# A change to a kernel

A Trainium2 kernel in raw Bass for eight cores. Each change is traced through the code before it is run; then its result is given, and at the end why.

## The inputs

From the reference program:

~~~python
kernel_name = 'mk_xattn_ffn_d2_seqx_r4_7e9017'
~~~

The reference program's inputs, by name, type and shape, before any split over the cores:

~~~text
x: float32 [16, 512, 256]
ctx_1024: float32 [16, 64, 256]
mask_Bx1xSxS2_fk0: float32 [16, 1, 512, 64]
mask_Bx1xSxS2_ik1: int32 [16, 1, 512, 64]
L0_xattn_Wq: float32 [256, 256]
L0_xattn_bq: float32 [256]
L0_xattn_Wk: float32 [256, 256]
L0_xattn_bk: float32 [256]
L0_xattn_Wv: float32 [256, 256]
L0_xattn_bv: float32 [256]
L0_xattn_Wo: float32 [256, 256]
L0_xattn_bo: float32 [256]
L0_ffn_w_gate: float32 [768, 256]
L0_ffn_w_up: float32 [768, 256]
L0_ffn_w_down: float32 [256, 768]
L1_xattn_Wo: float32 [256, 256]
L1_xattn_bo: float32 [256]
L1_ffn_gate_w: float32 [16, 256]
L1_ffn_e_bias: float32 [16]
L1_ffn_gate_proj: float32 [16, 128, 256]
L1_ffn_up_proj: float32 [16, 128, 256]
L1_ffn_down_proj: float32 [16, 256, 128]
L1_ffn_shared_gate_w: float32 [128, 256]
L1_ffn_shared_up_w: float32 [128, 256]
L1_ffn_shared_down_w: float32 [256, 128]
~~~

## The kernel

This version passes the check below. Parts that the changes do not touch are left out, as marked.

~~~python
import math
from contextlib import ExitStack
import concourse.bass as bass
from concourse import mybir
P = 128
F32, F16, BF16 = mybir.dt.float32, mybir.dt.float16, mybir.dt.bfloat16
I32, I16, U16, U32 = mybir.dt.int32, mybir.dt.int16, mybir.dt.uint16, mybir.dt.uint32
ALU, ACT, AX = mybir.AluOpType, mybir.ActivationFunctionType, mybir.AxisListType
RMAX = bass.bass_isa.ReduceOp.max
B, S, D = 16, 512, 256
CORES = 8
OWN = B // CORES
NT_OWN = OWN * S // P
KEYS, HEADS, HD = 64, 16, 16
NT = B * S // P
TPB = S // P
KC = D // P
# ... lines 18 to 27 left out
WS = 64.0
# ... lines 29 to 34 left out
def bc(ap, axis, n):
    a = ap.unsqueeze(axis)
    shape = list(a.shape)
    shape[axis] = n
    return a.to_broadcast(shape)
# ... lines 40 to 64 left out
    def sb(self, name, shape, dt):
        return self.ctx.enter_context(self.nc.sbuf_tensor(f"{self.name}_{name}", shape, dt))
# ... lines 67 to 109 left out
        self.words, self.at = words, 0
    def take(self, dt, *shape):
        size = math.prod(shape) * (2 if dt in (F32, I32) else 1)
        part = self.words[:, self.at:self.at + size]
        self.at += size
        assert self.at <= self.words.shape[1]
        names = "abcdef"[:len(shape)]
        part = part if dt == F16 else part.bitcast(dt)
        return part.rearrange(f"p ({' '.join(names)}) -> p {' '.join(names)}", **dict(zip(names, shape)))
def first_attention(nc, g, io, kbd, spare, wq, wo):
    HT, QP, SC, PT, OT, OUT = 1, 2, 4, 5, 6, 7
    SCALE = 0.25 / (WS * WS)
    SHARP = -ABSENT
    PAIR = 2
    N, COLS = NT // PAIR, PAIR * P
    MASKS = 4
    LOADS = (0, 1, 2, 4, 6, 10, 16)
    HALF = B // 2
    VB = 4
    EARLY = 2
    STATS = (slice(0, 2 * TPB), slice(2 * TPB, 6 * TPB), slice(6 * TPB, NT))
    BN_AT = {2: 4, 3: 4, 4: 8, 5: 7, 6: 7, 7: 7, 8: 7, 9: 6, 10: 6}
    SPREAD_MID = tuple(range(SC, SC + 2 * KC))
    SPREAD_LATE = tuple(range(SC + 2 * KC, SC + 6 * KC))
    keys_of = kbd.rearrange("p a b m h k -> p a b m (h k)")
    late = Region(spare.words[:, spare.at:])
    ctx_t = spare.take(F32, KC, B * KEYS)
    heads_out = late.take(F32, 2, KC, COLS)
    o_parts = late.take(F16, 2, 2, KC, COLS)
    w_raw = spare.take(F32, 4, KC, D)
    ctx_parts = spare.take(F16, 2, KC, B * KEYS)
    wkv = spare.take(F16, 2, 2, KC, D)
    inverse = spare.take(F32, KC, COLS)
    targets = [wkv[:, 0], wkv[:, 1], wq, wo]
# ... lines 144 to 149 stand in the diff
        bias = st.sb("bias", [P, D], F32)
        parity = st.sb("parity", [P, 2], F32)
        ident_ws = st.sb("ident_ws", [P, P], F32)
        normed = st.sb("normed", [P, 2, PAIR, D], F32)
        h_parts = st.sb("h_parts", [P, 2, 2, KC, COLS], F16)
        q_parts = st.sb("q_parts", [P, 2, 2, KC, COLS], F16)
        probs = st.sb("probs", [P, 2, PAIR, HEADS, KEYS], F32)
        row_max = st.sb("row_max", [P, 2, PAIR, HEADS], F32)
        probs_t = st.sb("probs_t", [P, PAIR, PAIRS, P], F32)
        mask = st.sb("mask", [P, MASKS, PAIR, KEYS], F32)
        ctx_loaded = [st.sem(f"ctx_loaded{c}") for c in range(2)]
        w_loaded = [st.sem(f"w_loaded{n}") for n in range(4)]
        x_loaded = [st.sem(f"x_loaded{n}") for n in range(len(LOADS) - 1)]
        mask_loaded = [st.sem(f"mask_loaded{n}") for n in range(MASKS)]
        loaded = {k: st.sem(f"loaded_{k}") for k in ("columns", "value_bias", "bias")}
        s = {k: st.sem(k) for k in (
            "tables", "head_tables", "cleared", "value_bias",
            "ctx_hi", "ctx_lo", "w_hi", "w_lo", "k_product", "k_hi", "k_lo", "kbd", "kbd_early_lo", "v_product", "v_stored",
# ... lines 168 to 173 stand in the diff
        ps_y = ps[:, 0, :].rearrange("p (t d) -> p t d", t=PAIR)
        ps_s = ps[:, 1:3, :].rearrange("p a (h k) -> p (a h) k", k=KEYS)
        ps_p = ps[:, 3:5, :].rearrange("p a (r q) -> p (a r) q", q=P)
        ps_o = ps[:, 5, :].rearrange("p (k n) -> p k n", k=KC)
        ps_d = ps[:, 6, :].rearrange("p (k n) -> p k n", k=KC)
        ps_q = ps[:, 7, :].rearrange("p (k n) -> p k n", k=KC)
        k_bank = [[1, 2], [5, 6]]
        v_bank = [3, 4, 5, 6]
        def live(n, lag):
            return 0 <= n - lag < N
        def key_cols(c):
            return slice(c * HALF * KEYS, (c + 1) * HALF * KEYS)
        with nc.Block() as block:
            @block.sync
            def _(sp):
                ctx = io["ctx_T"].rearrange("(k p) n -> p k n", p=P)
                weights = [io[f"L0_xattn_{name}"].rearrange("(k p) n -> p k n", p=P) for name in ("Wk", "Wv", "Wq", "Wo")]
                by_pair = io["mask0"].rearrange("(u t p) k -> u p t k", t=PAIR, p=P)
                def load_x(b):
                    sp.dma_start(g.res[:, TPB * b:TPB * (b + 1), :], io["x"][b].rearrange("(t p) d -> p t d", p=P)).then_inc(x_loaded[sum(b >= first for first in LOADS) - 1], 16)
                def load_mask(u):
                    sp.dma_start(mask[:, u % MASKS], by_pair[u]).then_inc(mask_loaded[u % MASKS], 16)
                def spill(c):
                    sp.wait_ge(s["residual"], 2 * (c + 1))
                    sp.dma_start(io["x1_spill"][:, c], g.res[:, c * TPB:(c + 1) * TPB, :]).then_inc(s["stored"], 16)
                sp.dma_start(ctx_t[:, :, key_cols(0)], ctx[:, :, key_cols(0)]).then_inc(ctx_loaded[0], 16)
                sp.dma_start(w_raw[:, 0], weights[0]).then_inc(w_loaded[0], 16)
                load_x(0)
                load_x(1)
                sp.dma_start(w_raw[:, 2], weights[2]).then_inc(w_loaded[2], 16)
                sp.dma_start(w_raw[:, 1], weights[1]).then_inc(w_loaded[1], 16)
                sp.dma_start(ctx_t[:, :, key_cols(1)], ctx[:, :, key_cols(1)]).then_inc(ctx_loaded[1], 16)
                load_mask(0)
                load_mask(1)
                load_x(2)
                load_x(3)
                sp.dma_start(w_raw[:, 3], weights[3]).then_inc(w_loaded[3], 16)
                sp.dma_start(bias[:, :], io["L0_xattn_bo"].rearrange("(a n) -> a n", a=1).to_broadcast([bias.shape[0], D])).then_inc(loaded["bias"], 16)
                load_mask(2)
                load_mask(3)
                for b in range(4, B):
                    load_x(b)
                for u in range(MASKS, N):
                    sp.wait_ge(s["masked"], PAIR * (u - MASKS + 1))
                    load_mask(u)
                    if u - MASKS in (OUT + 2, OUT + 4):
                        spill((u - MASKS - OUT) // 2 - 1)
                sp.wait_ge(s["stored"], 16 * OWN)
            @block.gpsimd
            def _(pool):
                nc.gpsimd.memset(g.ident32[:, :], 0.0).then_inc(s["tables"], 1)
                nc.gpsimd.memset(g.row_head[:, :, :], 1.0).then_inc(s["tables"], 1)
                pool.wait_ge(s["tables"], 2)
                nc.gpsimd.affine_select(out=g.ident32[:, :], in_=g.ident32[:, :], compare_op=ALU.not_equal,
                                        fill=1.0, base=0, pattern=[[-1, P]], channel_multiplier=1).then_inc(s["tables"], 1)
                nc.gpsimd.affine_select(out=g.row_head[:, :, :], in_=g.row_head[:, :, :], compare_op=ALU.is_ge,
                                        fill=0.0, base=0, pattern=[[-HD, HPP], [0, KEYS]],
                                        channel_multiplier=1).then_inc(s["tables"], 1)
                pool.wait_ge(s["tables"], 4)
                nc.gpsimd.affine_select(out=g.row_head[:, :, :], in_=g.row_head[:, :, :], compare_op=ALU.is_ge,
                                        fill=0.0, base=HD - 1, pattern=[[HD, HPP], [0, KEYS]],
                                        channel_multiplier=-1).then_inc(s["tables"], 1)
                nc.gpsimd.memset(g.ones_rows[:, :], 1.0).then_inc(s["cleared"], 1)
# ... lines 237 to 242 stand in the diff
                    nc.gpsimd.memset(parity[rows, e:e + 1], 1.0 / WS).then_inc(s["cleared"], 1)
                    nc.gpsimd.memset(ones_pair[rows, HD * e:HD * (e + 1)], 1.0).then_inc(s["cleared"], 1)
# ... lines 245 to 250 stand in the diff
                            v = probs[:, u % 2, t]
                            pool.wait_ge(s["max"], PAIR * u + t + 1)
                            nc.gpsimd.tensor_tensor(v, bc(row_max[:, u % 2, t], 2, KEYS), v, ALU.subtract).then_inc(s["shifted"], 1)
                        if live(n, OT) and t == 0:
                            u = n - OT
                            pool.wait_ge(s["o_hi"], u + 1)
                            nc.gpsimd.tensor_tensor(o_parts[:, u % 2, 1], heads_out[:, u % 2], o_parts[:, u % 2, 0], ALU.subtract).then_inc(s["o_lo"], 1)
                    if live(n, SC):
                        u = n - SC
                        pool.wait_ge(s["normed"], u + 1)
                        rows = g.res[:, PAIR * u:PAIR * (u + 1), :]
                        nc.gpsimd.tensor_tensor(rows, rows, bc(bias[:, :], 1, PAIR), ALU.add).then_inc(s["biased"], 1)
            @block.tensor
            def _(pe):
                def keys(c, h):
                    for k in range(KC):
                        for i, (a, b) in enumerate(PASSES):
                            last = nc.tensor.matmul(ps[:, k_bank[c][h], :], wkv[:, 0, a, k, P * h:P * (h + 1)],
                                                    ctx_parts[:, b, k, key_cols(c)],
                                                    start=(k == 0 and i == 0), stop=(k == KC - 1 and i == 2))
                    last.then_inc(s["k_product"], 1)
                def values(v):
                    def out(e, j, count):
                        return ps[KEYS * e:KEYS * (e + 1), v_bank[v], P * j:P * (j + count)]
                    def heads(row, e):
                        return row.rearrange("c (p e d) -> c e p d", e=2, d=HD)[:, e]
                    for i in range(2):
                        for e in range(2):
                            nc.tensor.matmul(out(e, 0, VB), g.ones_rows[:, 0:KEYS], bc(heads(g.bias_rows[:, i], e), 1, VB), start=(i == 0), stop=False)
                    for j in range(VB):
                        cols = slice(KEYS * (VB * v + j), KEYS * (VB * v + j + 1))
                        for k in range(KC):
# ... lines 283 to 311 left out
                def weigh(u):
# ... lines 313 to 317 left out
                    for m in range(KC):
                        for bank in (ps_d, ps_o):
                            for j in range(PAIRS // KC):
                                pair, rows = PAIRS // KC * m + j, slice(2 * HD * j, 2 * HD * (j + 1))
                                left = ones_pair[:, :] if bank is ps_d else vbd[:, PAIR * u // TPB, pair]
# ... lines 323 to 402 left out
            def _(act):
# ... lines 404 to 406 left out
                def contexts(c):
                    act.wait_ge(ctx_loaded[c], 16)
                    nc.scalar.copy(ctx_parts[:, 0, :, key_cols(c)], ctx_t[:, :, key_cols(c)]).then_inc(s["ctx_hi"], 1)
# ... lines 410 to 413 left out
                                             bias=key_bias[:, h:h + 1]).then_inc(s["k_hi"], 1)
                def spread(part, h, batches, heads):
                    for head in heads:
                        last = nc.scalar.activation(kbd[:, part, batches, h, head, :],
                                                    k_parts[:, part, h].rearrange("p (b k) -> p b k", k=KEYS)[:, batches], ACT.Copy,
                                                    scale=g.head_col[:, head:head + 1])
                    last.then_inc(s["kbd"], 1)
                def store_values(v):
                    act.wait_ge(s["v_product"], v + 1)
                    for e in range(2):
                        out = vbd[:, VB * v:VB * (v + 1), :, HD * e:HD * (e + 1)]
                        last = nc.scalar.activation(out, ps[:, v_bank[v], :].rearrange("p (b a d) -> p b a d", b=VB, d=HD), ACT.Copy,
                                                    scale=parity[:, e:e + 1])
                    last.then_inc(s["v_stored"], 1)
                def copy_out(u, t):
                    tile = PAIR * u + t
                    if u:
                        act.wait_ge(s["av"], u)
                    for half in range(2):
                        pairs = slice(PAIRS // 2 * half, PAIRS // 2 * (half + 1))
                        act.wait_ge(s["p_t"], 2 * tile + half + 1)
                        nc.scalar.copy(probs_t[:, t, pairs], ps_p[:, pairs]).then_inc(s["p_t_out"], 1)
                def exponent(u, t):
                    act.wait_ge(s["shifted"], PAIR * u + t + 1)
                    nc.scalar.activation(probs[:, u % 2, t], probs[:, u % 2, t], ACT.Exp, scale=SHARP).then_inc(s["exp"], 1)
                def query_hi(u):
                    act.wait_ge(s["q"], u + 1)
                    if u >= 2:
                        act.wait_ge(s["scores"], PAIR * (u - 1))
                    for m in range(KC):
                        last = nc.scalar.activation(q_parts[:, u % 2, 0, m], ps_q[:, m], ACT.Identity, bias=g.query_bias[:, m:m + 1])
                    last.then_inc(s["q_hi"], 1)
# ... lines 446 to 452 stand in the diff
                act.wait_ge(s["head_tables"], 2)
                keys(0)
                for h in range(KC):
                    act.wait_ge(s["k_hi"], h + 1)
                    spread(0, h, slice(0, EARLY), range(HPG))
                for n in range(N + OUT):
                    if live(n, OUT):
                        u = n - OUT
                        act.wait_ge(s["projected"], u + 1)
                        nc.scalar.activation(g.res[:, PAIR * u:PAIR * (u + 1), :], ps_y[:, :, :], ACT.Copy, scale=1.0 / WS).then_inc(s["residual"], 1)
                    if live(n, OT):
                        u = n - OT
# ... lines 465 to 473 stand in the diff
                        copy_out(n - PT, 1)
                    if live(n, OT):
                        u = n - OT
                        act.wait_ge(s["heads"], u + 1)
                        if u >= 2:
                            act.wait_ge(s["projected"], u - 1)
                        nc.scalar.copy(o_parts[:, u % 2, 0], heads_out[:, u % 2]).then_inc(s["o_hi"], 1)
                    if live(n, QP):
                        query_hi(n - QP)
                    if live(n, HT):
                        u = n - HT
                        act.wait_ge(s["h_t"], u + 1)
                        if u >= 2:
                            act.wait_ge(s["q"], u - 1)
                        nc.scalar.copy(h_parts[:, u % 2, 0], ps_h[:, :, :]).then_inc(s["h_hi"], 1)
                    if n == 1:
                        split(1)
                        contexts(1)
                    if live(n, SC):
                        exponent(n - SC, 0)
                    if live(n, SC):
                        exponent(n - SC, 1)
                    if live(n, 0):
                        u = n
                        act.wait_ge(s["stats"], 1 + (u >= STATS[1].start // PAIR) + (u >= STATS[2].start // PAIR))
                        if u >= 2:
                            act.wait_ge(s["h_t"], u - 1)
                        for t in range(PAIR):
                            tile = PAIR * u + t
                            last = nc.scalar.activation(normed[:, u % 2, t], g.res[:, tile, :], ACT.Identity, bias=g.shift[:, tile:tile + 1],
                                                        scale=g.rstd[:, tile:tile + 1])
                        last.then_inc(s["normed"], 1)
# ... lines 506 to 526 left out
            def _(dve):
# ... lines 528 to 549 left out
                def mask_and_fill(u, t):
# ... lines 551 to 557 left out
                    nc.vector.scalar_tensor_tensor(v, ps_s[:, :, :], -SCALE / ABSENT, bc(mask[:, u % MASKS, t], 1, HEADS), ALU.mult,
# ... lines 559 to 567 left out
                def normalise(u):
                    dve.wait_ge(s["recip"], u + 1)
                    if u >= 2:
                        dve.wait_ge(s["o_lo"], u - 1)
                    nc.vector.tensor_tensor(heads_out[:, u % 2], ps_o[:, :, :], inverse[:, :, :], ALU.mult).then_inc(s["heads"], 1)
# ... lines 573 to 596 left out
                for h in range(KC):
                    dve.wait_ge(s["k_lo"], h + 1)
                    low = bc(k_parts[:, 1, h, 0:EARLY * KEYS].rearrange("p (b k) -> p b k", b=EARLY), 2, HPG)
                    nc.vector.tensor_tensor(kbd[:, 1, 0:EARLY, h], low, bc(g.head_mask[:, :, :], 1, EARLY), ALU.mult).then_inc(s["kbd_early_lo"], 1)
                for n in range(N + OUT):
# ... lines 602 to 605 left out
                    if live(n, OT):
                        normalise(n - OT)
# ... lines 608 to 662 left out
def dequantise(nc, chain, raw, ratio, w_int, block_max, block_step, block_inv, done):
# ... lines 664 to 667 left out
    chain(nc.vector.tensor_tensor(w_int[:, :].rearrange("p (b q) -> p b q", q=QB), blocks, bc(block_inv[:, :], 2, QB), ALU.mult))
    chain(nc.vector.tensor_scalar(block_step[:, :], block_step[:, :], WS, None, ALU.mult))
    nc.vector.tensor_tensor(ratio.rearrange("p (b q) -> p b q", q=QB), w_int[:, :].rearrange("p (b q) -> p b q", q=QB),
                            bc(block_step[:, :], 2, QB), ALU.mult).then_inc(done, 1)
# ... lines 672 to 675 left out
        at = FF * which + P * (2 * pair + e)
# ... lines 677 to 700 left out
def ffn_in(nc, g, io, w_gu, w_d, scratch, x, own_gate, own_up):
# ... lines 702 to 704 left out
    at = 4 * WCOLS
# ... lines 706 to 722 left out
    with Stage(nc, "ffn_in") as st:
# ... lines 724 to 781 left out
        with nc.Block() as block:
# ... lines 783 to 842 left out
            def _(pe):
# ... lines 844 to 904 left out
                        pe.wait_ge(s["unit_kept"], n - SLOTS + 1)
                    project_in(nc, g, w_gu, which, pair, n % SLOTS, cand_parts, UP_COLS if which else GATE_COLS).then_inc(s["unit"], 1)
                    if n == 0:
                        pe.wait_ge(s["own_rounded"], 1)
                        turn_rows(own_int[:, 0], s["own_t"])
                    if n == PAIR_I:
                        pe.wait_ge(s["own_rounded"], 2)
                        pe.wait_ge(s["own_lo"], 1)
                        turn_rows(own_int[:, 1], s["own_t"])
                for n in range(2 * OWN_UNITS):
                    unit, which = n // 2, n % 2
                    c, pair = divmod(unit, PAIR_I)
                    if n < SLOTS:
                        pe.wait_ge(s["unit_kept"], n + SLOTS + 1)
                    else:
                        pe.wait_ge(s["own_up"] if (n - SLOTS) % 2 else s["own_gate"], (n - SLOTS) // 2 + 1)
                    pe.wait_ge(s["own_lo"], c + 1)
                    project_in(nc, g, w_gu, which, pair, n % SLOTS, own_parts, slice(S * c, S * (c + 1))).then_inc(s["own_unit"], 1)
                pe.wait_ge(s["decided"], 1)
                wanted = pe.value_load(fall_back[0:1, 0:1], min_val=0, max_val=1)
                with pe.If(wanted > 0):
                    visit = 0
                    for n in range(len(FULL)):
                        step, c, which, pair = FULL[n]
                        if fresh(n):
                            visit += 1
                            pe.wait_ge(f["rounded"], visit)
                            if visit > 1:
                                pe.wait_ge(f["h_lo"], visit - 1)
                            turn_rows(full_int, f["h_t"])
                            pe.wait_ge(f["h_lo"], visit)
                        if n >= 2:
                            pe.wait_ge(f[FREED[n - 2][0]], FREED[n - 2][1])
# ... lines 938 to 946 stand in the diff
                    for q in range(KC):
                        act.wait_ge(s["w_t"], KC * t + q + 1)
                        nc.scalar.copy(w_gu[:, 0, q, FF * t:FF * (t + 1)], ps16[KC * t + q][:, 0:FF]).then_inc(s["w_stored"], 1)
                def halve(n):
                    act.wait_ge(s["h_t"], n + 1)
                    if n >= 2:
                        act.wait_ge(s["product"], STEP * (n - 1))
                    nc.scalar.copy(h16[:, n % 2].rearrange("p k j q -> p (k j q)"), g.psum[:, 6 + n % 2, :]).then_inc(s["h16"], 1)
                halve(0)
                for n in range(STEPS):
                    for j in range(STEP):
                        u = STEP * n + j
                        act.wait_ge(s["product"], u + 1)
                        if n >= 2:
                            act.wait_ge(s["fold1"], n - 1)
                        banks = g.psum[:, 3 * j:3 * j + 3, :].rearrange("p b n -> p (b n)")
                        nc.scalar.activation(x[:, n % 2, j, GATE:UP + 1, :].rearrange("p m n -> p (m n)"), banks, ACT.Abs,
                                             scale=1.0 / WS)
                        nc.scalar.activation(x[:, n % 2, j, GATED], banks[:, 0:FF], ACT.Silu, scale=1.0 / WS).then_inc(s["silu"], 1)
                        if j == 0 and n + 1 < STEPS:
                            halve(n + 1)
                    if n == 0:
                        act.wait_ge(s["dequantised"], 3)
                        nc.scalar.copy(w_parts[:, 2, 0], ratio[:, 2]).then_inc(s["w_hi"], 1)
                for n in range(4):
                    t, q = divmod(n, KC)
                    act.wait_ge(s["w_t"], 4 + n + 1)
                    nc.scalar.copy(w_gu[:, 1, q, FF * t:FF * (t + 1)], ps16[n][:, 0:FF]).then_inc(s["w_stored"], 1)
                for part in range(2):
                    for q in range(2):
                        act.wait_ge(s["w_t"], 8 + 2 * part + q + 1)
                        nc.scalar.copy(w_d[:, part, 3 * q:3 * q + 3, :].rearrange("p i d -> p (i d)"),
                                       ps16[4 * (1 - part) + q][:, 0:FF]).then_inc(s["w_stored"], 1)
                def integers(out, of, done):
# ... lines 981 to 987 stand in the diff
                integers(cand[:, :, :], cand[:, :, :], s["rounded"])
                for c in range(OWN):
                    integers(own_int[:, c], g.res[:, c * TPB:(c + 1) * TPB, :], s["own_rounded"])
                    if c == 0:
                        act.wait_ge(s["cand_t"], 1)
                        high_part(cand_parts[:, 0], s["cand_hi"])
                def keep(n):
                    slot = 2 * (n % SLOTS)
                    pairs = slice(2 * (n % PAIR_I), 2 * (n % PAIR_I) + 2)
                    act.wait_ge(s["unit"], n + 1)
                    if n < PAIR_I:
                        nc.scalar.copy(cand_gate[:, pairs], g.psum[:, slot:slot + 2, 0:3 * P]).then_inc(s["unit_kept"], 1)
                    else:
                        nc.scalar.copy(cand_up[:, pairs], g.psum[:, slot:slot + 2, 0:2 * P]).then_inc(s["unit_kept"], 1)
                keep(0)
                act.wait_ge(s["own_t"], 1)
                high_part(own_parts[:, 0, :, 0:S], s["own_hi"])
                for n in range(1, 2 * PAIR_I):
                    keep(n)
                    if n == PAIR_I:
                        act.wait_ge(s["own_t"], 2)
# ... lines 1009 to 1015 stand in the diff
                    act.wait_ge(s["own_unit"], 2 * unit + 1)
                    nc.scalar.activation(own_gate[:, unit], g.psum[:, slot:slot + 2, :], ACT.Identity, scale=col(g, K_G)).then_inc(s["own_gate"], 1)
                def own_sigs(unit):
                    act.wait_ge(s["own_gate"], unit + 1)
                    if unit:
                        act.wait_ge(s["own_sig_int"], unit)
                    nc.scalar.activation(own_sig[:, :, :], own_gate[:, unit], ACT.Sigmoid, scale=col(g, S_G)).then_inc(s["own_sig"], 1)
                    act.wait_ge(s["own_sig"], unit + 1)
                    nc.scalar.activation(own_sig_int[:, unit], own_sig[:, :, :], ACT.Copy, scale=65536.0).then_inc(s["own_sig_int"], 1)
                for n, cols in enumerate((slice(P, 2 * P), slice(2 * P, 3 * P))):
                    nc.scalar.activation(gate_int[:, n], cand_gate[:, :, cols], ACT.Identity, scale=col(g, K_G)).then_inc(s["cand_gate"], 1)
                    if n == 0:
                        own_gates(0)
                    act.wait_ge(s["cand_gate"], n + 1)
                    if n:
                        act.wait_ge(s["cand_sig_int"], n)
                    nc.scalar.activation(cand_gate[:, :, 0:P], gate_int[:, n], ACT.Sigmoid, scale=col(g, S_G)).then_inc(s["cand_sig"], 1)
                    act.wait_ge(s["cand_sig"], n + 1)
                    nc.scalar.activation(sig_int[:, n], cand_gate[:, :, 0:P], ACT.Copy, scale=65536.0).then_inc(s["cand_sig_int"], 1)
                for unit in range(OWN_UNITS):
                    if unit:
                        own_gates(unit)
                    own_sigs(unit)
                act.wait_ge(s["decided"], 1)
                wanted = act.value_load(fall_back[0:1, 0:1], min_val=0, max_val=1)
                with act.If(wanted > 0):
                    visit = 0
                    gates = 0
                    for n in range(len(FULL)):
                        step, c, which, pair = FULL[n]
                        unit = PAIR_I * c + pair
                        if fresh(n):
# ... lines 1048 to 1063 left out
                        nc.scalar.activation(place, g.psum[:, slot:slot + 2, :], ACT.Identity, scale=col(g, K_G)).then_inc(f["gate_int"], 1)
                        act.wait_ge(f["gate_int"], gates)
                        nc.scalar.activation(own_sig[:, :, :], place, ACT.Sigmoid, scale=col(g, S_G)).then_inc(f["sig"], 1)
                        act.wait_ge(f["sig"], gates)
                        nc.scalar.activation(own_sig_int[:, 0], own_sig[:, :, :], ACT.Copy, scale=65536.0).then_inc(f["sig_int"], 1)
# ... lines 1069 to 1264 left out
def tail(nc, g, io, w_d, own_gate, own_up, wo, res, spare, more):
    HT, SC, EX, PT, AV, NORM, OT, OUT, RES, BN = 1, 2, 3, 4, 5, 6, 7, 8, 9, 10
# ... lines 1267 to 1294 left out
    with Stage(nc, "tail") as st:
# ... lines 1296 to 1316 left out
        earlier = st.sb("earlier", [P, GROUPS, GROUPS], F32)
# ... lines 1318 to 1330 left out
        s = {k: st.sem(k) for k in (
# ... lines 1332 to 1334 left out
            "recip", "heads", "a_t", "a_hi", "a_lo", "projected", "y", "residual",
# ... lines 1336 to 1345 left out
        def live(n, lag):
            return 0 <= n - lag < T
        def of_chunk(c):
            return slice(c * TPB, (c + 1) * TPB)
        with nc.Block() as block:
            @block.sync
            def _(sp):
# ... lines 1353 to 1363 left out
                sp.dma_start(e_bias[:, :], io["moe_e_bias"].rearrange("(a n) -> a n", a=1).to_broadcast([P, NE])).then_inc(loaded["gate"], 16)
# ... lines 1365 to 1380 left out
            def _(pool):
# ... lines 1382 to 1393 left out
                for m in range(KC):
                    keys = bc(ctx_parts[:, 1, m, :].rearrange("p (b k) -> p b k", b=OWN), 2, HPG)
                    nc.gpsimd.tensor_tensor(kbd[:, 1, :, m], keys, bc(g.head_mask[:, :, :], 1, OWN), ALU.mult).then_inc(s["kbd_lo"], 1)
# ... lines 1397 to 1417 left out
            def _(pe):
# ... lines 1419 to 1428 left out
                for n in range(T + OUT):
# ... lines 1430 to 1439 left out
                    if live(n, OT):
                        u = n - OT
# ... lines 1442 to 1447 left out
                    if live(n, SC):
# ... lines 1449 to 1455 left out
                        for e in range(2):
                            nc.tensor.matmul(ps[:, 1 + e, :], g.identb[:, :], bc(mask_fill[:, u], 1, HPP), start=True, stop=False)
# ... lines 1458 to 1528 left out
                        pe.wait_ge(s["w_lo"], x - WBUF + 1)
                    pe.wait_ge(s["r_lo"], PAIR_T * (c + 1))
                    if u >= 2:
                        pe.wait_ge(s["inner"], u - 1)
                    for q in range(2):
                        for k in range(KC):
                            at = INTER * (KC * q + k)
                            for i, (a, b) in enumerate(PASSES):
                                last = nc.tensor.matmul(ps[:, 2 * (u % 2) + q, :], w[:, x % WBUF, a, at:at + INTER],
                                                        h_t[:, b, k, c * S:(c + 1) * S],
                                                        start=(k == 0 and i == 0), stop=(k == KC - 1 and i == 2))
                    last.then_inc(s["gate_up"], 1)
                def down(u):
                    pe.wait_ge(s["lo"], u + 1)
                    if u >= 2:
                        pe.wait_ge(s["summed"], u - 1)
                    else:
                        pe.wait_ge(s["e_logits"], 2)
                    for t in range(TPB):
                        bank = ps[:, 4 + 2 * (u % 2) + t // 2, D * (t % 2):D * (t % 2 + 1)]
                        for i, (a, b) in enumerate(PASSES):
                            last = nc.tensor.matmul(bank, parts[:, u % PBUF, a, P * t:P * (t + 1)],
                                                    w[:, ORDER[u][0] % WBUF, b, 2 * KC * INTER:], start=(i == 0), stop=(i == 2))
                    last.then_inc(s["moe_down"], 1)
                turn_routed(0)
                logits(0)
                gate_up(0)
                turn_routed(1)
                logits(1)
                for u in range(1, UNITS + DOWN_LAG):
                    if u < UNITS:
                        gate_up(u)
                    if u >= DOWN_LAG:
# ... lines 1562 to 1568 stand in the diff
                def split(x):
                    act.wait_ge(raw_loaded[x % RAWBUF], 16 * (x // RAWBUF + 1))
                    if x >= WBUF:
                        act.wait_ge(s["moe_down"], LATEST[x - WBUF] + 1)
                    nc.scalar.mul(w[:, x % WBUF, 0], raw[:, x % RAWBUF], WS).then_inc(s["w_hi"], 1)
                o_high(0)
                o_high(1)
                act.wait_ge(loaded["ctx"], 16)
                nc.scalar.copy(ctx_parts[:, 0], ctx_t[:, :, :]).then_inc(s["prep_hi"], 1)
                o_high(2)
                act.wait_ge(loaded["w"], 16)
                nc.scalar.mul(wo[:, 0], w_raw[:, :, :], WS).then_inc(s["prep_hi"], 1)
                o_high(3)
                act.wait_ge(s["prep_hi"], CTX_HI)
                for m in range(KC):
                    for head in range(HPG):
                        last = nc.scalar.activation(kbd[:, 0, :, m, head, :], ctx_parts[:, 0, m, :].rearrange("p (b k) -> p b k", b=OWN), ACT.Copy,
                                                    scale=g.head_col[:, head:head + 1])
                last.then_inc(s["prep_hi"], 1)
                o_high(4)
                o_high(5)
                for x in range(WBUF):
                    split(x)
                act.wait_ge(loaded["gate"], 32)
                nc.scalar.mul(gate_parts[:, 0], gate_raw[:, :, :], WS).then_inc(s["prep_hi"], 1)
                def normalise(c, t):
                    act.wait_ge(s["stats"], OWN + c + 1)
                    if c:
                        act.wait_ge(s["r_t"], (c - 1) * PAIR_T + t // 2 + 1)
                    u = c * TPB + t
                    nc.scalar.activation(routed[:, t, :], res[:, u, :], ACT.Identity, bias=g.shift[:, u:u + 1],
                                         scale=g.rstd[:, u:u + 1]).then_inc(s["routed_act"], 1)
                for n in range(T + RES):
# ... lines 1602 to 1607 left out
                    if live(n, HT):
# ... lines 1609 to 1612 left out
                        nc.scalar.copy(h_parts[:, u % 4, 0], ps_h[:, :, :]).then_inc(s["h_hi"], 1)
                    if live(n, OT):
                        u = n - OT
# ... lines 1616 to 1618 left out
                        nc.scalar.copy(a_parts[:, u % 2, 0], ps_o[:, :, :]).then_inc(s["a_hi"], 1)
                    if live(n, 0):
# ... lines 1621 to 1624 left out
                        nc.scalar.activation(normed[:, u % 2], res[:, u, :], ACT.Identity, bias=g.shift[:, u:u + 1],
                                             scale=g.rstd[:, u:u + 1]).then_inc(s["normed"], 1)
                    if live(n, EX):
                        u = n - EX
                        act.wait_ge(s["shifted"], u + 1)
                        nc.scalar.activation(probs[:, u % 4], probs[:, u % 4], ACT.Exp, scale=1.0 / 16.0).then_inc(s["exp"], 1)
                    if live(n, PT):
                        u = n - PT
                        if u >= 2:
                            act.wait_ge(s["av"], u - 1)
                        for half in range(2):
                            pairs = slice(PAIRS // 2 * half, PAIRS // 2 * (half + 1))
                            act.wait_ge(s["p_t"], 2 * u + half + 1)
                            nc.scalar.copy(probs_t[:, u % 2, pairs], ps_p[:, pairs]).then_inc(s["p_t_out"], 1)
                    if n == RES + TPB + 2:
                        normalise(0, 2)
                        normalise(0, 3)
                def high(c):
                    for half in range(PAIR_T):
                        act.wait_ge(s["r_t"], PAIR_T * c + half + 1)
                        at = (c * TPB + 2 * half) * P
                        nc.scalar.copy(h_t[:, 0, :, at:at + 2 * P], ps_r[half].rearrange("p k t q -> p k (t q)")).then_inc(s["r_hi"], 1)
                def odds(c):
                    act.wait_ge(s["logits"], c + 1)
                    nc.scalar.activation(scores[:, of_chunk(c), :].rearrange("p t e -> p (t e)"), ps[:, 4 + c, 0:TPB * NE], ACT.Exp,
                                         scale=-1.0 / WS).then_inc(s["e_logits"], 1)
                def gate(u):
                    act.wait_ge(s["gate_up"], u + 1)
                    if u >= 2:
                        act.wait_ge(s["inner"], u - 1)
                    nc.scalar.activation(gated[:, u % 2], ps[:, 2 * (u % 2), :], ACT.Silu, scale=1.0 / WS).then_inc(s["gated"], 1)
                def high_of(u):
                    act.wait_ge(s["inner"], u + 1)
                    if u >= PBUF:
                        act.wait_ge(s["moe_down"], u - PBUF + 1)
                    nc.scalar.copy(parts[:, u % PBUF, 0], inner[:, u % 2]).then_inc(s["hi"], 1)
                high(0)
                odds(0)
                normalise(1, 2)
# ... lines 1664 to 1670 stand in the diff
                    if u == LATEST[x] and WBUF <= x + 2 < EXPERTS:
                        split(x + 2)
                    high_of(u)
            @block.vector
            def _(dve):
                steps = Chain(dve, s["stat_steps"])
                def o_low(u):
                    dve.wait_ge(s["o_hi"], u + 1)
                    nc.vector.tensor_tensor(o_parts[:, u, 1], o_int[:, u], o_parts[:, u, 0], ALU.subtract).then_inc(s["o_lo"], 1)
                for u in range(OWN * PAIR_I):
                    nc.vector.scalar_tensor_tensor(o_int[:, u], own_gate[:, u], col(g, K_O), own_up[:, u], ALU.mult, ALU.mult).then_inc(s["o_int"], 1)
                    if u == 2:
                        dve.wait_ge(s["prep_hi"], CTX_HI)
                        nc.vector.tensor_tensor(ctx_parts[:, 1], ctx_t[:, :, :], ctx_parts[:, 0], ALU.subtract).then_inc(s["prep_lo"], 1)
                    if u:
                        o_low(u - 1)
                o_low(OWN * PAIR_I - 1)
                def residual(c):
                    dve.wait_ge(s["down"], c + 1)
                    dve.wait_ge(x1_loaded[c], 16)
                    nc.vector.scalar_tensor_tensor(res[:, of_chunk(c), :], ps[:, TPB * c:TPB * (c + 1), 0:D], col(g, K_OUT), x1[:, c],
                                                   ALU.mult, ALU.add).then_inc(s["x2"], 1)
                    dve.wait_ge(s["x2"], c + 1)
                    for t in range(TPB):
                        last = nc.vector.bn_stats(g.stats[:, c * TPB + t, :], res[:, c * TPB + t, :])
                    steps(last)
                    finish_tiles(nc, steps, g, of_chunk(c), s["stats"])
                residual(0)
                dve.wait_ge(loaded["bias"], 16)
                dve.wait_ge(s["cleared"], 2)
                nc.vector.tensor_scalar(g.bias_rows[0:1, 0], bias_raw[:, :], WS, None, ALU.mult).then_inc(s["bias_split"], 1)
                dve.wait_ge(s["bias_split"], 1)
                nc.vector.scalar_tensor_tensor(bias_low[:, :], bias_raw[:, :], WS, g.bias_rows[0:1, 0], ALU.mult, ALU.subtract).then_inc(s["bias_split"], 1)
# ... lines 1704 to 1716 left out
                for n in range(T + BN):
                    if live(n, NORM):
                        u = n - NORM
                        dve.wait_ge(s["av"], u + 1)
                        nc.vector.reciprocal(row_sum[:, u % 2], ps_v[:, :, HD]).then_inc(s["recip"], 1)
# ... lines 1722 to 1727 left out
                    if live(n, NORM):
                        u = n - NORM
                        dve.wait_ge(s["recip"], u + 1)
                        if u >= 2:
                            dve.wait_ge(s["a_t"], u - 1)
                        nc.vector.tensor_tensor(heads_out[:, u % 2].rearrange("p (h d) -> p h d", d=HD), ps_v[:, :, 0:HD],
                                                bc(row_sum[:, u % 2], 2, HD), ALU.mult).then_inc(s["heads"], 1)
                    if live(n, OT):
                        u = n - OT
                        dve.wait_ge(s["a_hi"], u + 1)
                        nc.vector.tensor_tensor(a_parts[:, u % 2, 1], ps_o[:, :, :], a_parts[:, u % 2, 0], ALU.subtract).then_inc(s["a_lo"], 1)
                    if live(n, SC):
# ... lines 1740 to 1745 left out
                        nc.vector.tensor_tensor(probs[:, u % 4], ps_s[:, :, :], bc(row_max[:, u % 4], 2, KEYS), ALU.subtract).then_inc(s["shifted"], 1)
# ... lines 1747 to 1764 left out
                def choices():
# ... lines 1766 to 1768 left out
                    chain(tt(choice, scores[:, :, :], bc(e_bias[:, :], 1, T), ALU.add))
# ... lines 1770 to 1772 left out
                    sums, seconds = group_sum[:, :, :], second[:, :, :]
                    tt(sums, high[:, :, :, 0], high[:, :, :, 1], ALU.min)
                    chain(tt(seconds, low[:, :, :, 0], low[:, :, :, 1], ALU.max))
                    chain(tt(seconds, seconds, sums, ALU.max))
                    chain(tt(sums, high[:, :, :, 0], high[:, :, :, 1], ALU.max))
                    chain(tt(sums, sums, seconds, ALU.add))
                def groups():
                    others = group_sum[:, :, :].unsqueeze(2).to_broadcast([P, T, GROUPS, GROUPS])
                    this = group_sum[:, :, :].unsqueeze(3).to_broadcast([P, T, GROUPS, GROUPS])
# ... lines 1782 to 1784 left out
                    chain(tt(equal[:, :, :, :], equal[:, :, :, :], bc(earlier[:, :, :], 1, T), ALU.mult))
# ... lines 1786 to 1789 left out
                    chain(tt(by_group, by_group, bc(group_rank[:, :, :], 3, PER_GROUP), ALU.mult))
# ... lines 1791 to 1800 left out
                def weights():
# ... lines 1802 to 1807 left out
                    chain(tt(expert_w[:, 1:, :], scores[:, :, :].rearrange("p t e -> p e t"), bc(total[:, :], 1, NE), ALU.mult))
# ... lines 1809 to 1854 left out
        def sb(name, shape, dt):
            return ctx.enter_context(nc.sbuf_tensor(name, shape, dt))
# ... lines 1857 to 1930 left out
~~~

## The check

Each version is built for the chip and then run in the instruction-level simulator with its race detector on. The run must end, and the outputs must be finite and agree with the reference within bounds. A version can fail by a data race, a semaphore race, a deadlock, NaN or inf, wrong values, a read of memory that it has not written, or a refusal by the build. The simulator fills memory that was never written with NaN and refuses most reads of bytes that still belong to an earlier tile.

## Change 1, to the kernel above

~~~diff
--- before.py
+++ after.py
@@ -144,6 +144,7 @@
     with Stage(nc, "first") as st:
         vbd = st.sb("vbd", [P, B, PAIRS, 2 * HD], F32)
         ones_pair = st.sb("ones_pair", [P, 2 * HD], F32)
+        minus_one = st.sb("minus_one", [P, 1], F32)
         k_parts = st.sb("k_parts", [P, 2, KC, B * KEYS], F16)
         key_bias = st.sb("key_bias", [P, KC], F32)
         value_bias = st.sb("value_bias", [1, D], F32)
@@ -168,6 +169,7 @@
             "stat_steps", "stats", "normed", "h_t", "h_hi", "h_lo", "q", "q_hi", "q_lo", "scores", "masked", "fill",
             "biased",
             "filled", "max", "shifted", "exp", "p_t", "p_t_out", "av", "log", "recip", "heads", "o_hi", "o_lo",
+            "sums", "minus_one",
             "projected", "residual", "stored")}
         ps = g.psum
         ps_h = ps[:, 0, :].rearrange("p (k n) -> p k n", k=KC)
@@ -237,6 +239,8 @@
                 nc.gpsimd.memset(g.bias_rows[:, :, :], 0.0).then_inc(s["cleared"], 1)
                 nc.gpsimd.memset(parity[:, :], 0.0).then_inc(s["cleared"], 1)
                 nc.gpsimd.memset(ones_pair[:, :], 0.0).then_inc(s["cleared"], 1)
+                nc.gpsimd.memset(minus_one[:, :], -1.0).then_inc(s["minus_one"], 1)
+                pool.wait_ge(s["minus_one"], 1)
                 pool.wait_ge(s["cleared"], 4)
                 for e in range(2):
                     rows = slice(KEYS * e, KEYS * (e + 1))
@@ -245,6 +249,10 @@
                 pool.wait_ge(s["cleared"], 8)
                 pool.wait_ge(loaded["bias"], 16)
                 for n in range(SC, N + OT):
+                    if live(n, OT):
+                        u = n - OT
+                        pool.wait_ge(s["sums"], u + 1)
+                        nc.gpsimd.tensor_tensor(inverse[:, :, :], inverse[:, :, :], bc(minus_one[:, :], 1, KC).to_broadcast([P, KC, COLS]), ALU.pow).then_inc(s["recip"], 1)
                     for t in range(PAIR):
                         if live(n, SC):
                             u = n - SC
@@ -446,7 +454,6 @@
                 act.dma_start(key_bias[:, :], io["L0_xattn_bk"].rearrange("(k p) -> p k", p=P), allow_slow_non_contiguous=True).then_inc(loaded["columns"], 16)
                 act.dma_start(g.query_bias[:, :], io["L0_xattn_bq"].rearrange("(k p) -> p k", p=P), allow_slow_non_contiguous=True).then_inc(loaded["columns"], 16)
                 act.dma_start(value_bias[:, :], io["L0_xattn_bv"].rearrange("(a n) -> a n", a=1)).then_inc(loaded["value_bias"], 16)
-                nc.scalar.preload_act_table_set("natural_log_exp_and_others")
                 contexts(0)
                 split(0)
                 split(2)
@@ -465,9 +472,7 @@
                         act.wait_ge(s["av"], u + 1)
                         if u:
                             act.wait_ge(s["heads"], u)
-                        nc.scalar.activation(inverse[:, :, :], ps_d[:, :, :], ACT.Ln).then_inc(s["log"], 1)
-                        act.wait_ge(s["log"], u + 1)
-                        nc.scalar.activation(inverse[:, :, :], inverse[:, :, :], ACT.Exp, scale=-1.0).then_inc(s["recip"], 1)
+                        nc.scalar.copy(inverse[:, :, :], ps_d[:, :, :]).then_inc(s["sums"], 1)
                     if live(n, PT):
                         copy_out(n - PT, 0)
                     if live(n, PT):
@@ -938,9 +943,7 @@
                         project_in(nc, g, w_gu, which, pair, n % 2, full_parts, slice(0, S)).then_inc(f["unit"], 1)
             @block.scalar
             def _(act):
-                nc.scalar.preload_act_table_set("sqrt_and_others")
                 finish_stats(nc, act, g, "act", sems, NT)
-                nc.scalar.preload_act_table_set("silu_and_others")
                 for t in range(2):
                     act.wait_ge(s["dequantised"], t + 1)
                     nc.scalar.copy(w_parts[:, t, 0], ratio[:, t]).then_inc(s["w_hi"], 1)
@@ -981,7 +984,6 @@
                     nc.scalar.activation(out, of, ACT.Identity, bias=col(g, ROUND), scale=col(g, INV_H)).then_inc(done, 1)
                 def high_part(out, done):
                     nc.scalar.activation(out, h_banks, ACT.Identity, bias=col(g, UNROUND)).then_inc(done, 1)
-                nc.scalar.preload_act_table_set("sqrt_and_others")
                 act.wait_ge(s["scaled"], 1)
                 for n in range(METRICS):
                     act.wait_ge(cand_loaded[n], 16)
@@ -1009,7 +1011,6 @@
                         high_part(own_parts[:, 0, :, S:2 * S], s["own_hi"])
                 act.wait_ge(s["all_second"], 1)
                 nc.scalar.activation(norm[:, :], second[:, METRICS:], ACT.Sqrt).then_inc(s["norm"], 1)
-                nc.scalar.preload_act_table_set("sigmoid_and_others")
                 act.wait_ge(s["gate_scaled"], 1)
                 def own_gates(unit):
                     slot = 2 * (2 * unit % SLOTS)
@@ -1562,7 +1563,6 @@
                         down(u - DOWN_LAG)
             @block.scalar
             def _(act):
-                nc.scalar.preload_act_table_set("exp_and_others")
                 def o_high(u):
                     act.wait_ge(s["o_int"], u + 1)
                     nc.scalar.copy(o_parts[:, u, 0], o_int[:, u]).then_inc(s["o_hi"], 1)
@@ -1664,7 +1664,6 @@
                 normalise(1, 3)
                 high(1)
                 odds(1)
-                nc.scalar.preload_act_table_set("silu_and_others")
                 for u in range(UNITS):
                     x = ORDER[u][0]
                     gate(u)
~~~

### Trace

1. The hunks, in order.
 - `minus_one` [P,1] F32: new SBUF tensor in stage "first", 4 bytes per partition before any padding.
 - Semaphores `sums` and `minus_one` are added to the dict. `log` stays listed.
 - Pool prologue: a memset of `minus_one` to -1.0, then a wait on its own semaphore.
 - Pool loop: at the head of each trip with `live(n, OT)`, a wait on `sums`, then `inverse = inverse pow minus_one` in place, incrementing `recip`.
 - ACT prologue of "first": one table preload is removed.
 - ACT loop: Ln into `inverse`, the wait on `log`, and the Exp that incremented `recip` are replaced by one copy of `ps_d` (bank 6) into `inverse`, incrementing `sums`.
 - Next block's ACT stream: two preloads removed (sqrt, silu).
 - Further ACT hunks in that stream: preloads of sqrt and sigmoid removed.
 - Tail ACT: preloads of exp and silu removed.

2. Names and space. The semaphore `minus_one` shares a name with the SBUF tensor. Could that clash? `value_bias` and `normed` are each both an `st.sb` name and a key of `s`, so that pairing of kinds is already used by a version that builds. Two more semaphores join a printed set of roughly seventy, against the 256 on the core, of which some are reserved. The space growth is one tiny tensor; the stage total cannot be formed from the printed lines.

3. Prologue. The `cleared` increments before `pool.wait_ge(s["cleared"], 4)` are `ones_rows`, `bias_rows`, `parity`, `ones_pair`: four. The new memset increments `minus_one` instead, so that count is unchanged, and after the four per-half memsets it reaches 8 as awaited. The wait `pool.wait_ge(s["minus_one"], 1)` precedes any read. The Trainium skill's GPSIMD page warns that consecutive Pool instructions are no barrier between Q7 cores; here the wait exists, and each core also reads only its own partitions. The first read of `minus_one` is ordered behind its write.

4. Operand shape. `minus_one[:, :]` is [128,1]; `bc(..., 1, KC)` gives [128,2,1]; `.to_broadcast([P, KC, COLS])` gives [128,2,256]. `inverse` is `spare.take(F32, KC, COLS)`, also [128,2,256]. All three are F32 and in SBUF, and dim 0 is the partition. Pool does not touch PSUM: the PSUM read stays with ACT. Output and first input have the same access pattern, so each element is read before its own overwrite.

5. Is `ALU.pow` accepted in a Pool `tensor_tensor`? The Trainium skill does not say. No printed line uses it elsewhere. The instruction shape is otherwise that of the existing Pool subtracts and adds, and GPSIMD runs ops as software kernels. This remains a residual build risk, with no printed line showing a refusal.

6. Values. Formerly exp(-ln(d)) = 1/d. Now d^(-1) = 1/d. The divisor is the same `ps_d` that Ln was applied to, so it was positive in the passing code. `normalise` multiplies `ps_o` by `inverse`, as before. No scale factor changes.

7. First trip, u=0, n=6. ACT waits `av`>=1, copies `ps_d`, `sums`=1. Pool waits `sums`>=1, writes `inverse`, `recip`=1. DVE `normalise(0)` waits `recip`>=1, `heads`=1. ACT then waits `heads`>=1 for `o_hi`.
 u=1, n=7: ACT waits `av`>=2 and `heads`>=1, so it overwrites `inverse` only after DVE read it. DVE's read follows Pool's write through `recip`, so ACT against Pool is ordered too.
 Middle, u=10, n=16: ACT `heads`>=10, `sums`=11; Pool `recip`=11; DVE waits 11.
 Last: N = NT/2 with NT = 16*512/128 = 64, so N=32. Pool's range is 4..37, and u=31 falls at n=37. ACT's range reaches N+OUT-1 = 38. Both give 32 increments. Counts close, and each of `sums` and `recip` has a single incrementing engine.

8. Bank 6 reuse. PE may overwrite `ps_d` in `weigh(u)` after what wait? Lines 313 to 317 are left out. If that wait is on `heads`, the chain ACT copy → `sums` → Pool → `recip` → DVE → `heads` orders ACT's PSUM read before it. If it is on `recip`, the same chain holds up to Pool. If any left-out line waits on `log`, it would never be met, because the only printed increment of `log` is deleted with its one printed wait. `weigh` also writes `ps_o`, read by `normalise`, so a wait as late as `heads` is needed for that bank in any case and covers both. No printed line waits on `log`.

9. Does the new Pool position close a cycle? In trip n Pool now waits on `sums` for u=n-6 before `shifted` for u=n-4, t=0. What stands before ACT's copy in trip n: `residual` of u=n-7, which waits on `projected`, then `av` of n-6 and `heads` of n-7. `heads` of n-7 needs `recip` issued in Pool's trip n-1. `av` of n-6 needs `probs_t` copied out in ACT's trip n-1 (PT=5), whose exponents ran in ACT's trip n-2. None needs `shifted` of n-4. In the passing code the t=1 shift already stood behind `o_hi` of n-6, a later event in the same ACT trip than the new `sums`. Only the t=0 shift gains a wait.

10. The other side: `recip` of n-6 now needs Pool's trip n-1 to be over. That trip needs `max` for u=n-5, `o_hi` of n-7 and `normed` for n-5. ACT issues `normed` of n-5 in trip n-5 and `o_hi` of n-7 in trip n-1, both before trip n. The printed lag SC puts `max` of n-5 with trip n-1; DVE's exact placement is left out, but DVE's printed `normalise(n-OT)` is in trip n. ACT's end-of-trip `exponent` calls wait on `shifted`, issued by Pool in that same trip after `recip`, which needs only ACT's earlier copy. No cycle appears. Drain trips n=36,37 have no SC part and run only `recip` and `o_lo`.

11. Removed preloads. None increments a semaphore, and none has a wait attached. Do Sqrt, Silu, Sigmoid and Exp lose their tables? The Trainium skill's ScalarE page says a back-end pass places a load before every activation that needs one. Copy and Identity are fillers in every set. The removal costs table switches rather than results. Ln is gone from the printed code of "first", so Exp alone is left there.

12. Weighing. The riskiest new access is Pool's in-place write of `inverse`: ACT's next overwrite is closed by `act.wait_ge(s["heads"], u)`, and DVE's read by `dve.wait_ge(s["recip"], u + 1)`. What stays open is the acceptance of `pow` on Pool (step 5) and a possible unseen wait on `log` (step 8); no printed line realises either. The forecast is a pass, with a refusal by the build as the next most likely end.

Verdict before the run: it passes the check (chance of passing: 82 in 100).

### Result

The version passed the check.

## Why change 1 passed

A near version failed with a data race:

~~~text
RaceCondition: Serialization hazard (Pool instruction with Q7 core 4 writing SBUF partitions 64-79 then Pool instruction with Q7 core 0 writing SBUF partitions 64-79): the earlier instruction is Pool instruction #15 and engine Pool is only synchronized with Pool instructions through #14 when the current instruction issues; two Q7 cores both reading, or both writing, the same 16 SBUF partitions at the same time can corrupt data and hang the Pool engine (seen on trn2 hardware). Make the Pool engine wait for the earlier instruction's completion before it issues the current one.
Earlier instruction:
[cut]
~~~

From that version to this one:

~~~diff
--- before.py
+++ after.py
@@ -170,5 +170,5 @@
             "biased",
             "filled", "max", "shifted", "exp", "p_t", "p_t_out", "av", "log", "recip", "heads", "o_hi", "o_lo",
-            "sums",
+            "sums", "minus_one",
             "projected", "residual", "stored")}
         ps = g.psum
@@ -240,5 +240,6 @@
                 nc.gpsimd.memset(parity[:, :], 0.0).then_inc(s["cleared"], 1)
                 nc.gpsimd.memset(ones_pair[:, :], 0.0).then_inc(s["cleared"], 1)
-                nc.gpsimd.memset(minus_one[:, :], -1.0)
+                nc.gpsimd.memset(minus_one[:, :], -1.0).then_inc(s["minus_one"], 1)
+                pool.wait_ge(s["minus_one"], 1)
                 pool.wait_ge(s["cleared"], 4)
                 for e in range(2):
~~~

The place most easily broken is the Pool prologue. The memset of `minus_one[:, :]` covers all 128 partitions from start 0, so core 4 writes 64-79. Soon after come the memsets of `parity[rows, e:e + 1]` and `ones_pair[rows, ...]`. With e=1 their rows start at partition 64, so core 0 writes 64-79: a different core, on the same partitions. The tensors differ, so this is not a data dependency. The deciding rule, from the message, is that two Q7 cores writing the same 16 partitions must not overlap in time.

In the near version the `minus_one` memset raised no semaphore. `pool.wait_ge(s["cleared"], 4)` counts only `ones_rows`, `bias_rows`, `parity` and `ones_pair`, all issued before it. That fits "synchronized with Pool instructions through #14", and the repair, which only makes Pool wait for the `minus_one` memset, shows that #15 is that memset. The later instruction is cut from the message; likely it is the e=1 `parity` memset.

Here `.then_inc(s["minus_one"], 1)` and `pool.wait_ge(s["minus_one"], 1)` finish that memset before any half-partition memset issues. The kernel before the change had no such memset, and the four memsets that raise `cleared` ahead of that wait were already covered by `cleared` at 4.

In the main loop, the in-place `pow` is bracketed by `sums`, `recip` and `heads`.

The trace in hindsight. The forecast was right. Step 7 closed the `inverse` handoff and steps 9 and 10 the trip order. Step 3 noted the deciding wait but credited it only with ordering the read of `minus_one`; the overlap of the e=1 memsets at partition 64 was never tested. Only the count in step 2 is off: "a printed set of roughly seventy" should be 62 (43 in `s`, plus 2, 4, 6, 4 and 3), or 64 with the two added. Step 8 rested on left-out lines, and step 10 partly on DVE's unprinted order. The pass settles that the build and simulator accept `pow` on Pool and that no unseen wait on `log` stalls the run; acceptance on the chip is not run.

To carry over. When a Pool memset is added among others that start at different partitions, check that the Pool engine waits for its completion before the next instruction with another start partition in which a different Q7 core writes the same 16 partitions, even if the tensors are unrelated.
